# A change to a kernel

A Trainium2 kernel in raw Bass. Each change is traced through the code before it is run; then its result is given, and at the end why.

## The inputs

From the reference program:

~~~python
kernel_name = 'mk_adaln_ffn_d1_seqx_r4_936328'
_drawn_inputs = setup_inputs
def setup_inputs(seed: int=0):
    np.random.seed(seed)
    _w = jnp.asarray
    def _rec_inputs():
        import jax
        import jax.numpy as jnp
        _rk = jax.random.key(seed)
        x = -1.394e-06 + 0.9999 * jax.random.normal(jax.random.fold_in(_rk, 1), (16, 256, 512), jnp.float32)
        _lenS = 256 - jax.random.randint(jax.random.fold_in(_rk, 7), (16,), 0, max(1, 256 // 4) + 1, jnp.int32)
        _lenS2 = 256 - jax.random.randint(jax.random.fold_in(_rk, 8), (16,), 0, max(1, 256 // 4) + 1, jnp.int32)
        cond_2048 = -0.00499425 + 1.0058 * jax.random.normal(jax.random.fold_in(_rk, 11), (16, 512), jnp.float32)
        return (x, cond_2048)
    x, cond_2048 = _rec_inputs()
    def _L0_cond_setup():
        import jax, jax.numpy as jnp
        import numpy as np
        B, T, D = (16, 128, 512)
        key = jax.random.key(seed)
        k0, k1, k2, k3 = jax.random.split(key, 4)
        scale = 1.0 / np.sqrt(D)
        return {'initial_state': jax.random.normal(k0, (B, D), jnp.float32), 'inputs': jax.random.normal(k1, (B, T, D), jnp.float32), 'W_ih': jax.random.normal(k2, (D, 3 * D), jnp.float32) * scale, 'W_hh': jax.random.normal(k3, (D, 3 * D), jnp.float32) * scale, 'b_ih': jnp.zeros((3 * D,), jnp.float32), 'b_hh': jnp.zeros((3 * D,), jnp.float32)}
    _L0_cond_all = _L0_cond_setup()
    _L0_cond_in = {k: v for k, v in _L0_cond_all.items() if k in ('W_ih', 'W_hh', 'b_ih', 'b_hh')}
    del _L0_cond_all
    def _L0_ffn_setup():
        import jax, jax.numpy as jnp
        import numpy as np
        TOP_K = 2
        key = jax.random.key(seed)
        ks = jax.random.split(key, 5)
        B, T, D, E, H = (4, 512, 512, 8, 352)
        s = 1.0 / np.sqrt(D)
        sh = 1.0 / np.sqrt(H)
        return {'x': jax.random.normal(ks[0], (B, T, D), dtype=jnp.float32), 'Wg': jax.random.normal(ks[1], (E, D), dtype=jnp.float32) * s, 'W1': jax.random.normal(ks[2], (E, H, D), dtype=jnp.float32) * s, 'W2': jax.random.normal(ks[3], (E, H, D), dtype=jnp.float32) * s, 'W3': jax.random.normal(ks[4], (E, D, H), dtype=jnp.float32) * sh}
    _L0_ffn_all = _L0_ffn_setup()
    _L0_ffn_in = {k: v for k, v in _L0_ffn_all.items() if k in ('Wg', 'W1', 'W2', 'W3')}
    del _L0_ffn_all
    return {'x': x, 'cond_2048': cond_2048, 'L0_cond_W_ih': _L0_cond_in['W_ih'], 'L0_cond_W_hh': _L0_cond_in['W_hh'], 'L0_cond_b_ih': _L0_cond_in['b_ih'], 'L0_cond_b_hh': _L0_cond_in['b_hh'], 'L0_ffn_Wg': _L0_ffn_in['Wg'], 'L0_ffn_W1': _L0_ffn_in['W1'], 'L0_ffn_W2': _L0_ffn_in['W2'], 'L0_ffn_W3': _L0_ffn_in['W3']}
def setup_inputs(seed=0):
    import zlib
    import numpy as np
    out = dict(_drawn_inputs(seed))
    spreads = {'L0_cond_b_ih': (0.0, 0.1), 'L0_cond_b_hh': (0.0, 0.323)}
    factors = {'cond_2048': 3.616}
    for name, (base, spread) in spreads.items():
        noise = np.random.default_rng([zlib.crc32(name.encode()), seed]).standard_normal(out[name].shape)
        drawn = base * np.exp(spread * noise) if base else spread * noise
        out[name] = jnp.asarray(drawn.astype(out[name].dtype))
    for name, factor in factors.items():
        out[name] = (out[name] * factor).astype(out[name].dtype)
    return out
~~~

## The kernel

This version passes the check below. Parts that the changes do not touch are left out, as marked.

~~~python
import itertools
from collections import namedtuple
from contextlib import ExitStack
import concourse.bass as bass
from concourse import mybir
F32 = mybir.dt.float32
F32R = mybir.dt.float32r
F16 = mybir.dt.float16
I32 = mybir.dt.int32
U32 = mybir.dt.uint32
ALU = mybir.AluOpType
ACT = mybir.ActivationFunctionType
AX_X = mybir.AxisListType.X
RMAX = bass.bass_isa.ReduceOp.max
P = 128
def gru_moe_kernel(nc, x_feat, x_tok, h0_feat, w_hh, b_feat, w_gate, w_units, w_inproj, out):
    CHUNKS, _, K, CHUNK_TOK = x_feat.shape
    B = h0_feat.shape[2]
    D = K * P
    M = 3 * K
    E = w_gate.shape[2]
    UNITS = w_units.shape[0]
    HE = UNITS * P // E
    WI = w_inproj.shape[0]
    MW = M // WI
# ... lines 26 to 39 left out
    PARTS = ((0, 0), (0, 1), (1, 0))
    assert GS == 8 and E == 8 and HE == 352 and TILES == 71 and FULL == 57
    FIRST = 52
    CYCLE = 4
    MAIN_TILES = (T - FIRST) // CYCLE
    MAG_AT = ((-1, -1, 0), (1, 2, 6), (7, 8, 12), (13, 14, 18), (19, 20, 24), (25, 26, 30), (31, 32, 32),
              (41, 40, 39))
    HIGH_AT = tuple((6 * e + 3, 6 * e + 4, 6 * e + 5) for e in range(6)) + ((36, 37, 38), (44, 46, 48))
    ORDER = ((0, 1, 2),) * 6 + ((0, 2, 1), (1, 0, 2))
    LOW_AT = tuple(tuple((6 * e + 4 + 2 * i, 6 * e + 5 + 2 * i) for i in range(3)) for e in range(5))
# ... lines 50 to 55 stand in the diff
    OUT_ROWS = (64,) * 28 + (96,) * 24
    assert sum(OUT_ROWS) == NTOK and len(OUT_ROWS) == FIRST
    def base(j):
        return FIRST + CYCLE * j
    def stage(j):
        return (j + 7) // 2 if j < FULL else GROUPS
    BLOCKS = T // BS
    EARLY = 12
    HALF, GATE = M // 2, M // 3
    Batch = namedtuple("Batch", "block wide first last bank at")
    Taken = namedtuple("Taken", "block first last batch half at")
    WIDE = 7
    BATCHES = [Batch(0, 0, 0, HALF, 0, -1), Batch(0, 0, HALF, M, 1, -1)]
    for i in range(1, EARLY + 1):
        t = BS * (i - 1)
        if i % 2:
            BATCHES += [Batch(i, 0, 0, GATE, 1, t), Batch(i, 0, GATE, 2 * GATE, 1, t + 1),
                        Batch(i, 0, 2 * GATE, M, 0, t + 2)]
        else:
            BATCHES += [Batch(i, 0, s * M // BS, (s + 1) * M // BS, 1 - s % 2, t + s) for s in range(BS)]
    t = BS * EARLY
    BATCHES += [Batch(EARLY + 1, 0, 0, HALF, 1, t - 1), Batch(EARLY + 1, 0, HALF, M, 2, t)]
    for u in range(WIDE, UNITS_X):
        BATCHES += [Batch(2 * u, 1, s * M // BS, (s + 1) * M // BS, 2 * (s % 2), GS * u - at)
                    for s, at in enumerate((6, 5, 2, 1))]
    MADE = [sum(b.block <= i for b in BATCHES) for i in range(BLOCKS)]
    TAKEN = []
# ... lines 83 to 95 left out
    def batch_at(t):
        return [("G", n) for n, b in enumerate(BATCHES) if b.at == t and n > 1]
# ... lines 98 to 144 left out
    for b in main + tail:
# ... lines 146 to 155 left out
        elif b[0] == "G" and BATCHES[b[1]].bank == 1:
# ... lines 157 to 173 left out
    with ExitStack() as ctx:
        def sb(name, shape, dt=F32):
            return ctx.enter_context(nc.sbuf_tensor(name, shape, dt))
        def ps(name, shape, dt=F32):
            return ctx.enter_context(nc.psum_tensor(name, shape, dt))
        def sem(name):
            return ctx.enter_context(nc.semaphore(name))
# ... lines 181 to 186 left out
        whh = sb("whh", [P, 2, K, M * P], F16)
        bias = sb("bias", [P, 2, M])
        gi_bias = sb("gi_bias", [P, M])
# ... lines 190 to 198 left out
        wexp = sb("wexp", [P, E, WCOLS], F16)
        wih = sb("wih", [P, WI, 2, MW * K * P], F16)
        x_raw = sb("x_raw", [P, K, P])
        xs = sb("xs", [P, 2, K, P], F16)
        gi = sb("gi", [P, 3, M, BTOK])
# ... lines 204 to 207 left out
        mags = opening_part[:, 2 * K * E:2 * K * E + 12]
        spare = wexp[:].rearrange("p e n -> p (e n)").bitcast(F32)
        def place(slot, lo, hi):
            return spare[:, slot * SLOT + lo:slot * SLOT + hi]
        whh_raw = spare[:, 0:K * M * P].rearrange("p (k m) -> p k m", k=K)
        square = place(4, 0, 2 * P).rearrange("p (a b) -> p a b", a=2)
        filler = place(4, 2 * P, 2 * P + 2 * (DUMMY + 1))
        WORK = 4 * D
        work = sb("work", [P, WORK // 4 + 2 * HE + HB * P])
        cols = [0]
        def part(n):
            cols[0] += n
            return work[:, cols[0] - n:cols[0]]
        ysc_0 = part(D)
        sig = part(HE)
        hid = part(HE)
        hidT = part(HB * P).bitcast(F16).rearrange("p (c t) -> p c t", t=P)
# ... lines 225 to 230 stand in the diff
        xg = (xgt[:, 0:2 * D],) + tuple(late_slot(i) for i in range(4))
        xT = tuple(v.rearrange("p (c t) -> p c t", t=P) for v in (xgt[:, 2 * D:4 * D],
                                                                 *(late_slot(i) for i in range(4, 7))))
        ysc = (ysc_0,) + tuple(late_slot(i).bitcast(F32) for i in (7, 8))
        hidTs = (hidT,) + tuple(late_slot(i)[:, 0:2 * HB * P].rearrange("p (c t) -> p c t", t=P)
                                for i in (9, 10))
        hid16s = (hid16, late_slot(11)[:, 0:2 * HB * P].rearrange("p (i n) -> p i n", i=2))
        def x_slot(j):
            return 0 if j < MAIN_TILES else 1 + (j - MAIN_TILES) % 3
        def g_slot(j):
            return 0 if j < MAIN_TILES else 1 + (j - MAIN_TILES) % 4
        def t_slot(j):
            return 0 if j < MAIN_TILES else 1 + (j - MAIN_TILES) % 2
        def h_slot(j):
# ... lines 245 to 250 stand in the diff
        yscale = sb("yscale", [P, 2])
        xrow = sb("xrow", [P, 2 * D], F16)
        score = sb("score", [P, E])
        top = sb("top", [P, 8])
        top_i = sb("top_i", [P, 8], U32)
        top_f = sb("top_f", [P, 2])
        hot = sb("hot", [P, 2, E])
        pairs = sb("pairs", [P, E], F16)
        gap = sb("gap", [P, 1])
# ... lines 260 to 279 left out
        prep_bits = sb("prep_bits", [P, 3], I32)
        prep_exp = sb("prep_exp", [P, 3], F16)
# ... lines 282 to 287 left out
        wi_sum = sb("wi_sum", [P, WI])
        wi_most = sb("wi_most", [P, 1])
        wi_pw = sb("wi_pw", [P, 1])
        wi_sc = sb("wi_sc", [P, 1])
# ... lines 292 to 312 left out
        BATCH_BANKS = (gi_ps, b_ps, gi2_ps)
        GI_BATCHES = len(BATCHES)
        def route_ps(g):
            return a_ps if g < LAST else gi_ps
        small_loaded = sem("small_loaded")
        whh_loaded = [sem(f"whh_loaded_{k}") for k in range(K)]
        x_loaded = sem("x_loaded")
        wi_loaded = [sem(f"wi_loaded_{p}") for p in range(WI)]
        raw_loaded = [[sem(f"raw_loaded_{e}_{w}") for w in range(3)] for e in range(E)]
        filled = sem("filled")
# ... lines 323 to 328 stand in the diff
        whh_hi = sem("whh_hi")
        wi_mag = sem("wi_mag")
        h_measured = sem("h_measured")
        h_turned = sem("h_turned")
        h_topped = sem("h_topped")
        h_spread = sem("h_spread")
        wi_measured = sem("wi_measured")
        wi_turned = sem("wi_turned")
        wi_topped = sem("wi_topped")
        wi_spread = sem("wi_spread")
        wi_scaled = sem("wi_scaled")
        wi_hi = sem("wi_hi")
        wi_lo = sem("wi_lo")
# ... lines 342 to 350 left out
        prep_measured = sem("prep_measured")
# ... lines 352 to 395 left out
        SC_W, SC_H, SC_G, SC_PW, SC_PH, SC_PG, SC_IH, SC_INV, SC_GAP = range(9)
        SC_SEED, SC_MINUS = 10, 11
        bhn = bias[:, 1, 2 * K:M].unsqueeze(2).to_broadcast([P, K, B])
        def scale(i):
            return sc[:, i:i + 1]
# ... lines 401 to 405 left out
        def raw_in(e, w):
            if e == E - 1:
                return (place(7, RAW3, RAW3 + RAW2), place(7, 0, RAW2), work[:, 0:HB * D])[w]
            return place(RAW_SLOT[e], *((0, RAW2), (RAW2, RAW3), (RAW3, SLOT))[w])
# ... lines 410 to 415 left out
        def wi_raw(p):
            n = MW * K * P
            return spare[:, 2 * SLOT + p * n:2 * SLOT + (p + 1) * n]
# ... lines 419 to 424 left out
        ACT_HIGHS = 2
# ... lines 426 to 428 left out
        def _(sp):
# ... lines 430 to 434 left out
            def load_unit(e, w, i):
                got = raw_loaded[e][w]
                if w < 2:
                    up = raw_in(e, w).rearrange("p (k h) -> p k h", k=K)
                    u = e * HE // P + i
                    lo, hi = max(e * HE, u * P), min((e + 1) * HE, (u + 1) * P)
                    sp.dma_start(up[:, :, lo - e * HE:hi - e * HE],
                                 w_units[u][:, w * K * P:(w + 1) * K * P].rearrange("p (c h) -> p c h", h=P)
                                 [:, :, lo - u * P:hi - u * P]).then_inc(got, 16)
                    return
                rows = w_units.rearrange("u p n -> (u p) n")[:, 2 * K * P:3 * K * P]
                n = min(P, HE - i * P)
                sp.dma_start(raw_in(e, 2)[0:n, i * D:(i + 1) * D],
                             rows[e * HE + i * P:e * HE + i * P + n]).then_inc(got, 16)
            def load_units(e, w, lo=0, hi=None):
                units = range(RAW_DMAS[e][w] // 16)
# ... lines 451 to 456 stand in the diff
                            sp.wait_ge(prep_lo, lows(before, w))
                            load_units(e, w, 0, 2)
                        elif t == LOW_AT[before][i][1] + 2:
                            load_units(e, w, 2)
                if t == LAST_RAW_AT[2]:
                    load_units(E - 1, 2)
                elif t == LAST_RAW_AT[1]:
                    sp.wait_ge(prep_lo, lows(E - 2, 0))
                    load_units(E - 1, 1)
                elif t == LAST_RAW_AT[0]:
                    sp.wait_ge(prep_lo, lows(E - 2, 2))
                    load_units(E - 1, 0)
# ... lines 469 to 512 left out
                sp.wait_ge(rows_turned, 16 * (g + 1))
                sp.dma_start(h_tok[g * P:(g + 1) * P], xrow[:]).then_inc(h_stored, 16)
            load_x(0)
            sp.dma_start(h_now[:, 1], h0_feat).then_inc(small_loaded, 16)
            sp.dma_start(bias[:], b_feat).then_inc(small_loaded, 16)
            sp.dma_start(wg_raw[:], w_gate).then_inc(small_loaded, 16)
            for k in range(K):
                sp.dma_start(whh_raw[:, k], w_hh[:, k]).then_inc(whh_loaded[k], 16)
            for p in range(WI):
                sp.dma_start(wi_raw(p), w_inproj[p]).then_inc(wi_loaded[p], 16)
# ... lines 523 to 531 stand in the diff
                if t < FIRST:
                    sp.wait_ge(gh_ready, 3 * t + 1)
                if t % GS == (4 if t < LATE_X else 2) and t // GS + 2 < UNITS_X:
                    load_x(t // GS + 2)
                load_raw(t)
                if t % GS == 1 and t >= GS:
                    turn_rows(t // GS - 1)
                if t % GS == 3 and t >= GS:
                    store_rows(t // GS - 1)
                if t < FIRST:
# ... lines 542 to 561 left out
            turn_gathered(MAIN_TILES + 2)
            store_rows(LAST)
            turn_gathered(MAIN_TILES + 3)
            take_up(MAIN_TILES + 4)
            take_up(MAIN_TILES + 5)
            take_up(MAIN_TILES + 6)
            for j in range(MAIN_TILES + 4, TILES):
                turn_gathered(j)
                if j + 3 < TILES:
                    take_up(j + 3)
# ... lines 572 to 582 stand in the diff
                pool.wait_ge(h_stored, 16 * there)
                if j - 4 >= MAIN_TILES:
                    pool.wait_ge(gathered_turned[j % 4], 16 * (j // 4))
                elif j >= MAIN_TILES:
                    pool.wait_ge(gi_mm, GI_BATCHES)
                elif j:
                    pool.wait_ge(gathered_turned[(j - 1) % 4], 16 * ((j - 1) // 4 + 1))
                else:
                    pool.wait_ge(prep_mag, 3 * E)
                pool.indirect_dma_start(
# ... lines 593 to 595 left out
            def add_rows(j):
# ... lines 597 to 601 left out
                pool.indirect_dma_start(
                    out=out, out_offset=bass.IndirectOffsetOnAxis(ap=mt[:, j % RING, 0:1].bitcast(I32), axis=0),
                    in_=ysc[y_slot(j)], in_offset=None, compute_op=ALU.add,
# ... lines 605 to 614 left out
            def grow(g):
                grown = scan[:, 0, E + 1:2 * E + 1]
                if g < GROUPS:
                    pool.wait_ge(route_ops, route(g, "COUNT"))
                    chain(G.tensor_tensor(fill[:], fill[:], count[:], ALU.add))
                    chain(G.tensor_scalar(grown, fill[:], float(P), None, ALU.is_ge))
                    chain(G.tensor_scalar(done[:], grown, float(-P), None, ALU.mult))
                    chain(G.tensor_tensor(fill[:], fill[:], done[:], ALU.add))
                else:
                    chain(G.tensor_scalar(grown, fill[:], 0.0, None, ALU.is_gt))
                for i in range(3):
                    n = 1 << i
                    chain(G.tensor_tensor(scan[:, i + 1, E:2 * E], scan[:, i, E:2 * E],
                                          scan[:, i, E - n:2 * E - n], ALU.add))
                chain(G.tensor_tensor(ahead[:], row_no[:], tiles[:], ALU.subtract))
                chain(G.tensor_scalar(mine[:], scan[:, 3, E:2 * E], ahead[:, 0:1], None, ALU.is_equal))
                chain(G.tensor_tensor(mine[:], mine[:], grown, ALU.mult))
                chain(G.tensor_tensor(fold[:], mine[:], next_v[:], ALU.mult))
                for n in (4, 2, 1):
                    chain(G.tensor_tensor(fold[:, 0:n], fold[:, 0:n], fold[:, n:2 * n], ALU.add))
                chain(G.tensor_tensor(taken[:], taken[:], fold[:, 0:1], ALU.add))
                G.tensor_copy(tile_list[:, g:g + 1], taken[:]).then_inc(list_ready, 1)
                if g < GROUPS:
                    chain(G.tensor_tensor(tiles[:], tiles[:], scan[:, 3, 2 * E - 1:2 * E], ALU.add))
                    chain(G.tensor_tensor(tiles[:], tiles[:], scan[:, 0, 2 * E:2 * E + 1], ALU.add))
                    chain(G.tensor_tensor(next_v[:], next_v[:], grown, ALU.add))
            chain(G.memset(square[:, 0], 0.0))
            chain(G.memset(square[:, 1], 1.0))
            chain(G.iota(row_i[:], pattern=[[0, 1]], base=0, channel_multiplier=1))
            chain(G.affine_select(out=square[:, 0], in_=square[:, 0], compare_op=ALU.not_equal, fill=1.0,
                                  base=0, pattern=[[-1, P]], channel_multiplier=1))
            G.affine_select(out=square[:, 1], in_=square[:, 1], compare_op=ALU.is_gt, fill=0.0,
                            base=0, pattern=[[1, P]], channel_multiplier=-1).then_inc(consts, 1)
            chain(G.memset(filler[:], 0.0))
            chain(G.iota(filler[:].rearrange("p (n c) -> p n c", c=2)[:, :, 0:1].bitcast(I32),
                         pattern=[[0, DUMMY + 1], [0, 1]], base=NOBODY, channel_multiplier=0))
            pool.sem_inc(filled, 1)
            for raw in [raw_in(e, 2) for e in (0, 1, 2, 7)]:
                chain(G.memset(raw[HE - (HB - 1) * P:P, (HB - 1) * D:HB * D], 0.0))
            chain(G.memset(scan[:], 0.0))
            chain(G.memset(fill[:], 0.0))
            chain(G.memset(tiles[:], 0.0))
            chain(G.memset(taken[:], float(DUMMY)))
# ... lines 658 to 663 stand in the diff
                    gather(MAIN_TILES)
                    gather(MAIN_TILES + 1)
                for j in range(MAIN_TILES):
                    if t == base(j) - 3:
                        pool.wait_ge(gh_ready, behind_n(t))
                        gather(j)
                    elif t == base(j) + 8:
                        pool.wait_ge(gh_ready, behind_n(t))
                        add_rows(j)
                g, s = divmod(t - GS, GS)
# ... lines 674 to 700 left out
        def _(act):
            S = nc.scalar
            def x_magnitude(u):
# ... lines 704 to 708 left out
                S.activation(xrow[:, 0:K * P], x_raw[:].rearrange("p k t -> p (k t)"), ACT.Abs,
                             accum_out=x_sum[:]).then_inc(x_mag, 1)
            def x_high(u):
                act.wait_ge(x_scaled, u + 1)
                act.wait_ge(gi_mm, MADE[2 * u - 1])
                S.activation(xs[:, 0], x_raw[:], ACT.Copy, scale=x_sc[:]).then_inc(x_hi, 1)
            def wi_magnitude(p):
# ... lines 716 to 718 left out
                else:
                    act.wait_ge(whh_mag, K)
                S.activation(prep_junk, wi_raw(p), ACT.Abs, accum_out=wi_sum[:, p:p + 1]).then_inc(wi_mag, 1)
            def wi_high(p):
                act.wait_ge(wi_scaled, 1)
                S.activation(wih[:, p, 0], wi_raw(p), ACT.Copy, scale=wi_sc[:]).then_inc(wi_hi, 1)
            n_mag = [0]
            def measure(e, w):
                act.wait_ge(raw_loaded[e][w], RAW_DMAS[e][w])
                if e:
                    act.wait_ge(prep_measured, e + 1)
                if n_mag[0]:
                    act.wait_ge(prep_mag, n_mag[0])
                else:
                    act.wait_ge(wi_mag, WI)
                raw = raw_in(e, w)
                S.activation(xgt[:, 0:raw.shape[1]], raw, ACT.Abs, accum_out=prep_sum[:, w:w + 1]
                             ).then_inc(prep_mag, 1)
                n_mag[0] += 1
            def prep(t):
                for e in range(E):
                    for w in range(3):
                        if t == MAG_AT[e][w]:
                            measure(e, w)
                    if t in HIGH_AT[e]:
                        i = HIGH_AT[e].index(t)
                        w = ORDER[e][i]
                        act.wait_ge(prep_scale, e + 1)
                        if i == 0:
# ... lines 748 to 754 stand in the diff
                            act.wait_ge(prep_lo, lows(e - 1, w))
                        elif e == 7:
                            act.wait_ge(prep_lo, 6 * e + 2 * i)
                        S.activation(split_out(e, w, 0), raw_in(e, w), ACT.Copy,
                                     scale=prep_sc[:, e % 2, w:w + 1]).then_inc(prep_hi, 1)
            def seed(gh, values, seeded):
                S.activation(gh[:], values.unsqueeze(2).to_broadcast([P, K, 2, B]), ACT.Copy,
                             scale=scale(SC_SEED)).then_inc(seeded, 1)
            def gi_of(t, gate):
# ... lines 764 to 767 left out
            def gru_acts(t):
                act.wait_ge(gru_ops, gru(t, "R"))
                S.activation(rs[:], rpre[:], ACT.Sigmoid, scale=scale(SC_INV)).then_inc(sig_r, 1)
# ... lines 771 to 776 left out
                S.activation(nt[:], npre[:], ACT.Tanh).then_inc(tanh_n, 1)
                act.wait_ge(gru_ops, gru(t, "Z"))
                S.activation(zs[:], zpre[:], ACT.Sigmoid, scale=scale(SC_MINUS)).then_inc(sig_z, 1)
                if t + 1 < T:
                    seed(gz_ps, gi_of(t + 1, 1), z_seeded)
            def gate_sigmoid(j):
# ... lines 783 to 786 left out
                S.activation(sig[:], a_ps[:, 0:HE], ACT.Sigmoid, scale=inverse(j, 0)).then_inc(sig_a, 1)
            def magnitude(j):
                act.wait_ge(ffn_ops, ffn(j, "HID"))
                S.activation(mag_junk, hid[:], ACT.Abs, accum_out=asum[:, j % 2:j % 2 + 1]
                             ).then_inc(hid_mag, 1)
            def hidden_hi(j):
# ... lines 793 to 801 left out
                S.activation(hid16s[h_slot(j)][:, 0, 0:HE], hid[:], ACT.Copy, scale=hscale[:, 0:1]
                             ).then_inc(hid_hi, 1)
            def take_hidden(j):
# ... lines 805 to 811 left out
                S.copy(hidTs[t_slot(j)].rearrange("p c t -> p (c t)"), turned_ps[:, 0:2 * HB * P]
                       ).then_inc(tail_taken, 1)
            def take_y(j):
# ... lines 815 to 818 left out
                S.activation(ysc[y_slot(j)], y_ps[:], ACT.Copy, scale=yscale[:, j % 2:j % 2 + 1]
                             ).then_inc(y_taken, 1)
            def probabilities(g):
                act.wait_ge(route_ops, route(g, "GAP"))
                for i in range(2):
                    S.activation(meta_sb[:, g, i, 1:2], gap[:], ACT.Sigmoid,
                                 scale=sc[:, SC_GAP + i:SC_GAP + i + 1]).then_inc(probs, 1)
            act.wait_ge(setup, 1)
            S.activation(opening[:], iota_e[:, 0:1], ACT.Sigmoid)
            x_magnitude(0)
            for k in range(K):
# ... lines 830 to 836 stand in the diff
                S.activation(whh[:, 0, k], whh_raw[:, k], ACT.Copy, scale=scale(SC_W)).then_inc(whh_hi, 1)
# ... lines 838 to 847 stand in the diff
            act.wait_ge(gates_open, 1)
            seed(gr_ps, gi_of(0, 0), r_seeded)
            seed(gn_ps, bhn, n_seeded)
            seed(gz_ps, gi_of(0, 1), z_seeded)
            for t in range(T):
                gru_acts(t)
                if t % GS == 1 and t >= LATE_X and t // GS + 1 < UNITS_X:
                    x_high(t // GS + 1)
                j, s = divmod(t - FIRST, CYCLE)
                if j >= 0:
# ... lines 858 to 887 left out
        def _(dve):
            V = nc.vector
            n_setup = [0]
            def chain(ins):
                n_setup[0] += 1
                ins.then_inc(setup, 1)
                dve.wait_ge(setup, n_setup[0])
            def exponents(bits, exp, sums):
                chain(V.tensor_scalar(bits, sums.bitcast(I32), 0x7F800000, None, ALU.bitwise_and))
                return V.tensor_scalar(exp, bits, 2.0 ** -23, 87.0, ALU.mult, ALU.max)
            def largest(top, diag, turned, n):
                chain(V.tensor_reduce(top[0:n], turned, AX_X, ALU.max))
                return V.tensor_scalar(diag[0:n, 0:n], ident[0:n, 0:n], top[0:n, 0:1], None, ALU.mult)
            def scales(pw, s, spread):
                chain(V.tensor_scalar(pw.bitcast(I32), spread, 2.0 ** 23, None, ALU.mult))
                chain(V.tensor_scalar(s.bitcast(I32), spread, -(2.0 ** 23), float((127 + 14 + 127) << 23),
                                      ALU.mult, ALU.add))
            def x_measure(u):
# ... lines 906 to 908 left out
                exponents(x_bits[:], x_exp[:], x_sum[:]).then_inc(x_measured, 1)
# ... lines 910 to 914 left out
            def x_scale(u):
                dve.wait_ge(x_spread, u + 1)
                scales(x_pw[:], x_sc[:], X_SPREAD)
                if u:
                    chain(V.tensor_scalar(gi_inv[:, u % 2:u % 2 + 1], wi_pw[:], 2.0 ** -28, x_pw[:],
                                          ALU.mult, ALU.mult))
                dve.sem_inc(x_scaled, 1)
            def x_low(u):
                dve.wait_ge(x_hi, u + 1)
                V.scalar_tensor_tensor(out=xs[:, 1], in0=x_raw[:], scalar=x_sc[:], in1=xs[:, 0],
                                       op0=ALU.mult, op1=ALU.subtract).then_inc(x_lo, 1)
            def wi_scale():
                dve.wait_ge(wi_mag, WI)
                chain(V.tensor_reduce(wi_most[:], wi_sum[:], AX_X, ALU.max))
                exponents(prep_bits[:, 0:1], prep_exp[:, 0:1], wi_most[:]).then_inc(wi_measured, 1)
                dve.wait_ge(wi_turned, 1)
                largest(prep_top, prep_diag, TURNED[0:1], 1).then_inc(wi_topped, 1)
                dve.wait_ge(wi_spread, 1)
                scales(wi_pw[:], wi_sc[:], SPREAD[:, 0:1])
# ... lines 934 to 940 stand in the diff
                i, first, last, batch, half, _ = TAKEN[n]
                width = BTOK * (1 + BATCHES[batch].wide)
                made = BATCH_BANKS[BATCHES[batch].bank][:, 0:(last - first) * width]
                dve.wait_ge(gi_mm, batch + 1)
                V.scalar_tensor_tensor(
                    out=gi[:, i % 3, first:last],
                    in0=made.rearrange("p (m t) -> p m t", t=width)[:, :, half * BTOK:(half + 1) * BTOK],
                    scalar=gi_inv[:, i // 2 % 2:i // 2 % 2 + 1],
                    in1=gi_bias[:, first:last].unsqueeze(2).to_broadcast([P, last - first, BTOK]),
                    op0=ALU.mult, op1=ALU.add).then_inc(gi_taken, 1)
# ... lines 951 to 956 left out
            def low(e, i, w, part):
                half = raw_in(e, w).shape[1] // 2
                at = slice(part * half, (part + 1) * half)
                dve.wait_ge(prep_hi, 3 * e + i + 1)
                V.scalar_tensor_tensor(out=split_out(e, w, 1)[:, at], in0=raw_in(e, w)[:, at],
                                       scalar=prep_sc[:, e % 2, w:w + 1], in1=split_out(e, w, 0)[:, at],
                                       op0=ALU.mult, op1=ALU.subtract).then_inc(prep_lo, 1)
            def gru_step(t):
                now, new = t % 2, (t + 1) % 2
                i, at = t // BS, t % BS * B
                gi_n = gi[:, i % 3, 2 * K:M, at:at + B]
# ... lines 968 to 972 left out
                def halves(dst, gh):
                    op(V.tensor_reduce(dst, gh[:].rearrange("p k a b -> p k b a"), AX_X, ALU.add))
# ... lines 975 to 981 left out
                op(V.tensor_tensor(rh[:], rs[:], hn[:], ALU.mult))
                after("R_HN")
                if t % BS == 0:
                    dve.wait_ge(gi_taken, taken_upto(i, M))
                op(V.scalar_tensor_tensor(out=npre[:], in0=rh[:], scalar=scale(SC_INV), in1=gi_n,
                                          op0=ALU.mult, op1=ALU.add))
# ... lines 988 to 991 left out
                op(V.scalar_tensor_tensor(out=nmh[:], in0=nt[:], scalar=scale(SC_H), in1=h_now[:, now],
                                          op0=ALU.mult, op1=ALU.subtract))
# ... lines 994 to 997 left out
                op(V.tensor_tensor(znh[:], zs[:], nmh[:], ALU.mult))
                after("Z_NH")
                for dst in (parts[:, :, 0], h_now[:, new]):
                    op(V.tensor_tensor(dst, h_now[:, now], znh[:], ALU.add))
                after("H_NEW")
                op(V.tensor_tensor(parts[:, :, 1], h_now[:, new], parts[:, :, 0], ALU.subtract))
            def expert_measure(e):
                dve.wait_ge(prep_mag, 3 * (e + 1))
                exponents(prep_bits[:], prep_exp[:], prep_sum[:]).then_inc(prep_measured, 1)
# ... lines 1007 to 1016 left out
            def expert_table(e):
                V.tensor_scalar(etab[:, e, 0:2], prep_pw[:, 0:2], 2.0 ** -14, scale(SC_IH),
                                ALU.mult, ALU.mult).then_inc(etab_made, 1)
                V.tensor_scalar(etab[:, e, 2:4], prep_pw[:, 2:3].to_broadcast([P, 2]), 2.0 ** -28, None,
                                ALU.mult).then_inc(etab_made, 1)
# ... lines 1022 to 1062 left out
            def rank_scores(g):
                dve.wait_ge(score_mm, g + 1)
                route_op(g, "SCORE", V.tensor_reduce(
                    score[:], route_ps(g)[:, 0:2 * E].rearrange("p (e h) -> p e h", h=2), AX_X, ALU.add))
# ... lines 1067 to 1077 left out
            def pair(g):
                dve.wait_ge(route_ops, route(g, "HOT_1"))
                route_op(g, "PAIRS", V.tensor_tensor(pairs[:], hot[:, 0], hot[:, 1], ALU.add), False)
                if g:
                    dve.wait_ge(probs, 2 * g)
                route_op(g, "GAP", V.tensor_tensor(gap[:], top[:, 0:1], top[:, 1:2], ALU.subtract), False)
# ... lines 1084 to 1088 left out
            def take_ranks(g):
                dve.wait_ge(rank_mm, g + 1)
                route_op(g, "RANK", V.tensor_tensor(rank[:], route_ps(g)[:, 0:E], base_e[:], ALU.add), False)
# ... lines 1092 to 1094 left out
            def positions(g):
                dve.wait_ge(route_ops, route(g, "COUNT"))
                route_op(g, "PICK", V.tensor_tensor(pick[:], hot[:], rank[:].unsqueeze(1).to_broadcast([P, 2, E]),
                                                    ALU.mult))
                route_op(g, "POS", V.tensor_reduce(pos[:], pick[:], AX_X, ALU.add))
# ... lines 1100 to 1102 left out
                route_op(g, "BASE", V.tensor_tensor(base_e[:], base_e[:], count[:], ALU.add))
# ... lines 1104 to 1106 left out
            def gate(j):
                dve.wait_ge(sig_a, j + 1)
                ffn_op(j, "GATE", V.scalar_tensor_tensor(out=hid[:], in0=a_ps[:, 0:HE], scalar=inverse(j, 0),
                                                         in1=sig[:], op0=ALU.mult, op1=ALU.mult))
            def hidden(j):
                dve.wait_ge(b_mm, j + 1)
                ffn_op(j, "HID", V.scalar_tensor_tensor(out=hid[:], in0=b_ps[:, 0:HE], scalar=inverse(j, 1),
                                                        in1=hid[:], op0=ALU.mult, op1=ALU.mult))
            def hidden_scale(j):
# ... lines 1116 to 1120 left out
                ffn_op(j, "UP_SCALE", V.tensor_scalar(hscale[:].bitcast(I32), hexp[:].bitcast(I32), -1.0,
                                                      float((127 + 14 + 127) << 23), ALU.mult, ALU.add))
                if j >= 2:
                    dve.wait_ge(y_taken, j - 1)
                ffn_op(j, "DOWN_SCALE", V.tensor_scalar(yscale[:, j % 2:j % 2 + 1], hexp[:],
                                                        mt[:, j % RING, 1:2], inverse(j, 2), ALU.mult, ALU.mult))
            def hidden_lo(j):
                dve.wait_ge(hid_hi, j + 1)
                half = hid16s[h_slot(j)]
                ffn_op(j, "HID_LO", V.scalar_tensor_tensor(out=half[:, 1, 0:HE], in0=hid[:], scalar=hscale[:, 0:1],
                                                           in1=half[:, 0, 0:HE], op0=ALU.mult, op1=ALU.subtract))
            for e in range(E):
                chain(V.memset(iota_e[:, e:e + 1], float(e)))
            chain(V.tensor_scalar(base_e[:], iota_e[:], float(CAP), None, ALU.mult))
            chain(V.tensor_scalar(next_v[:], iota_e[:], float(SLOTS), float(DUMMY), ALU.mult, ALU.subtract))
# ... lines 1136 to 1143 left out
            chain(V.tensor_reduce(mags[:, 5:6], h_now[:, 1].rearrange("p k b -> p (k b)"), AX_X, ALU.max,
                                  apply_absolute_value=True))
            chain(V.tensor_reduce(mags[:, 6:7], wg_raw[:].rearrange("p k e -> p (k e)"), AX_X, ALU.max,
                                  apply_absolute_value=True))
            chain(V.tensor_scalar(mags[:, 5:6], mags[:, 5:6], 1.0, None, ALU.max))
            x_measure(0)
            chain(V.tensor_copy(gi_bias[:], bias[:, 0]))
            chain(V.tensor_tensor(gi_bias[:, 0:2 * K], bias[:, 0, 0:2 * K], bias[:, 1, 0:2 * K], ALU.add))
            x_largest(0)
            x_scale(0)
            exponents(prep_bits[:, 0:2], prep_exp[:, 0:2], mags[:, 5:7]).then_inc(h_measured, 1)
            V.tensor_scalar(xs[:, 0], x_raw[:], x_sc[:], None, ALU.mult).then_inc(x_hi, 1)
            dve.wait_ge(h_turned, 1)
            largest(prep_top, prep_diag, TURNED[0:2], 2).then_inc(h_topped, 1)
            x_low(0)
            dve.wait_ge(h_spread, 1)
            scales(sc[:, SC_PH:SC_PG + 1], sc[:, SC_H:SC_G + 1], SPREAD[:, 0:2])
            chain(V.tensor_scalar(scale(SC_IH), scale(SC_PH), 2.0 ** -14, None, ALU.mult))
            chain(V.tensor_scalar(h_now[:, 0], h_now[:, 1], scale(SC_H), None, ALU.mult))
            first = h_parts(2 * GS - 1)
            chain(V.tensor_copy(first[:, :, 0], h_now[:, 0]))
            chain(V.tensor_tensor(first[:, :, 1], h_now[:, 0], first[:, :, 0], ALU.subtract))
            chain(V.tensor_scalar(scale(SC_GAP), scale(SC_PG), 2.0 ** -14, scale(SC_IH), ALU.mult, ALU.mult))
            chain(V.tensor_scalar(scale(SC_GAP + 1), scale(SC_GAP), -1.0, None, ALU.mult))
# ... lines 1168 to 1176 stand in the diff
            scales(scale(SC_PW), scale(SC_W), SPREAD[:, 0:1])
# ... lines 1178 to 1184 stand in the diff
                                             in1=whh[:, 0, k], op0=ALU.mult, op1=ALU.subtract))
# ... lines 1186 to 1192 stand in the diff
            chain(V.tensor_scalar(scale(SC_MINUS), scale(SC_INV), -1.0, None, ALU.mult))
            assert n_setup[0] == N_SETUP, n_setup
            take_batch(0)
            take_batch(1)
            for t in range(T):
                gru_step(t)
                if t >= BS * EARLY:
                    for n in taken_at(t):
                        take_batch(n)
# ... lines 1202 to 1238 left out
        def _(pe):
            def recur(t):
# ... lines 1241 to 1244 left out
                for j in range(K):
                    for k in range(K):
                        pe.matmul(gr_ps[:, j, 0], whh[:, 1, k, j * P:(j + 1) * P], h[:, k, 0],
# ... lines 1248 to 1250 left out
                for j in range(K):
                    for k in range(K):
                        mm = pe.matmul(gr_ps[:, j], whh[:, 0, k, j * P:(j + 1) * P], h[:, k],
                                       start=False, stop=True, skip_group_check=True)
                mm.then_inc(gh_ready, 1)
                for dst, first, seeded in ((gn_ps, 2 * K, n_seeded), (gz_ps, K, z_seeded)):
                    pe.wait_ge(seeded, t + 1)
                    for j in range(K):
                        m = first + j
                        for k in range(K):
                            for i in range(2):
                                mm = pe.matmul(dst[:, j], whh[:, i, k, m * P:(m + 1) * P], h[:, k],
                                               start=False, stop=True, skip_group_check=True)
                    mm.then_inc(gh_ready, 1)
            def project(n):
# ... lines 1266 to 1268 left out
                if bank_taken(n, bank):
                    pe.wait_ge(gi_taken, bank_taken(n, bank))
                if n > 1 and bank == 1 and B_BEFORE_BATCH[n]:
                    pe.wait_ge(ffn_ops, ffn(B_BEFORE_BATCH[n] - 1, "HID"))
                if n == 0:
                    pe.wait_ge(x_scaled, 1)
                elif n > 1 and not bank and (i + 1) // 2 < UNITS_X:
                    pe.wait_ge(x_scaled, (i + 1) // 2 + 1)
                at = i % 2 * BTOK
# ... lines 1278 to 1284 stand in the diff
                                           wih[:, p, w_part, (b * K + k) * P:(b * K + k + 1) * P],
                                           xs[:, x_part, k, at:at + width],
                                           start=(c == 0 and k == 0), stop=(c == 2 and k == K - 1))
                mm.then_inc(gi_mm, 1)
            experts = {}
            def expert_of(j):
                g = stage(j)
                pe.wait_ge(list_ready, g + 1)
                v = pe.value_load(tile_list[j:j + 1, g:g + 1], min_val=0, max_val=DUMMY)
                experts[j] = (v >> 5) & 7
# ... lines 1295 to 1359 left out
            def turn_exponents(e):
                pe.wait_ge(prep_measured, e + 2)
                if e > 0:
                    pe.wait_ge(prep_scale, e)
                pe.matmul(TURNED, prep_exp[:], ident[:], start=True, stop=True).then_inc(prep_turned, 1)
# ... lines 1365 to 1410 left out
            pe.matmul(TURNED[0:2], prep_exp[:, 0:2], ident[:], start=True, stop=True).then_inc(h_turned, 1)
            pe.wait_ge(h_topped, 1)
            pe.matmul(SPREAD[:, 0:2], ones[0:2, :], prep_diag[0:2, 0:2], start=True, stop=True).then_inc(h_spread, 1)
            pe.wait_ge(prep_measured, 1)
            pe.matmul(TURNED[0:1], prep_exp[:, 0:1], ident[:], start=True, stop=True).then_inc(prep_turned, 1)
            pe.wait_ge(prep_topped, 1)
            pe.matmul(SPREAD[:, 0:1], ones[0:1, :], prep_diag[0:1, 0:1], start=True, stop=True).then_inc(prep_spread, 1)
            pe.wait_ge(wi_measured, 1)
            pe.matmul(TURNED[0:1], prep_exp[:, 0:1], ident[:], start=True, stop=True).then_inc(wi_turned, 1)
            pe.wait_ge(wi_topped, 1)
            pe.matmul(SPREAD[:, 0:1], ones[0:1, :], prep_diag[0:1, 0:1], start=True, stop=True).then_inc(wi_spread, 1)
            for _ in range(10):
                pe.matmul(b_ps[:], ident[:], whh[:, 0, 0, 0:512], start=True, stop=True)
# ... lines 1424 to 1429 stand in the diff
                    run(work)
            for work in tail:
                run(work)
def kernel(x, cond_2048, L0_cond_W_ih, L0_cond_W_hh, L0_cond_b_ih, L0_cond_b_hh,
           L0_ffn_Wg, L0_ffn_W1, L0_ffn_W2, L0_ffn_W3):
    import numpy as np
    import concourse.bacc as bacc
    from concourse import mybir as mb
    from concourse.bass_utils import run_bass_kernel_spmd
    x = np.asarray(x)
    B, T, D = x.shape
    K, M = D // P, 3 * D // P
    E, H, _ = np.asarray(L0_ffn_W1).shape
    STEPS, WI = 32, 4
# ... lines 1444 to 1454 left out
    w_inproj = np.ascontiguousarray(
        w_ih.reshape(K, P, WI, M // WI, P).transpose(2, 1, 3, 0, 4)).reshape(WI, P, -1)
    b_feat = np.ascontiguousarray(
        np.stack([np.asarray(L0_cond_b_ih), np.asarray(L0_cond_b_hh)]).reshape(2, M, P).transpose(2, 0, 1))
# ... lines 1459 to 1469 left out
    args = [nc.dram_tensor(f"in_{n}", a.shape, mb.dt.from_np(a.dtype), kind="ExternalInput").ap()
# ... lines 1471 to 1475 left out
~~~

## The check

Each version is built for the chip and then run in the instruction-level simulator with its race detector on. The run must end, and the outputs must be finite and agree with the reference within bounds. A version can fail by a data race, a semaphore race, a deadlock, NaN or inf, wrong values, a read of memory that it has not written, or a refusal by the build. The simulator fills memory that was never written with NaN and refuses most reads of bytes that still belong to an earlier tile. The race detector takes semaphore waits and drains, with what follows from them, as order. Queue order serves between TensorE's matmuls and transposes, except in the row-tile case below; on another engine it does not order a compute instruction's write after an earlier compute instruction's read, whatever the distance. It also counts as data races, when nothing orders them, two engines on one PSUM bank and 32-partition quadrant, reads included; two matmuls from different row tiles of one tiling mode into one bank and quadrant; and two Pool instructions in which different Q7 cores both read or both write the same 16 partitions, the cores being counted from each operand's start partition. A wait on an engine's compute instruction covers its earlier compute instructions. Most reads of SBUF or PSUM bytes last written under another tensor's name are refused, padding included.

## Change 1, to the kernel above

~~~diff
--- before.py
+++ after.py
@@ -50,6 +50,8 @@
     LOW_AT += (((34, 34), (35, 35), (36, 36)), ((37, 37), (38, 38), (39, 39)), ((45, 45), (47, 47), (49, 49)))
     RAW_SLOT = (7, 5, 6, 7, 5, 6, 7, 7)
     RAW_AFTER = {3: 0, 4: 1, 5: 2, 6: 3}
+    FIRST_RAW = {0: ((1, 2, 0, None),), 1: ((2, 0, 0, 2),), 2: ((2, 0, 2, None),), 3: ((2, 1, 0, 2),),
+                 4: ((2, 1, 2, None),), 5: ((2, 2, 0, None),)}
     LAST_RAW_AT = (39, 38, 20)
     def lows(e, w):
         return 6 * e + 2 * (ORDER[e].index(w) + 1)
@@ -225,6 +227,7 @@
         mag_junk = sig.bitcast(F16)[:, 0:HE]
         hid16 = sb("hid16", [P, 2, HB * P], F16)
         prep_junk = xgt[:, 0:MW * K * P]
+        prep_scaled = place(7, 0, MW * K * P)
         late = wih[:].rearrange("p a b n -> p (a b n)")
         def late_slot(i):
             return late[:, 2 * D * i:2 * D * (i + 1)]
@@ -245,6 +248,7 @@
             return 0 if j < MAIN_TILES else (j - MAIN_TILES) % 2
         def y_slot(j):
             return 0 if j < MAIN_TILES else (j + 1 - MAIN_TILES) % 3
+        scaled = prep_scaled
         asum = sb("asum", [P, 2])
         hexp = sb("hexp", [P, 1])
         hscale = sb("hscale", [P, 1])
@@ -323,6 +327,8 @@
         meta_filled = sem("meta_filled")
         out_ready = sem("out_ready")
         consts = sem("consts")
+        pool_scaled = sem("pool_scaled")
+        pool_low = sem("pool_low")
         setup = sem("setup")
         whh_mag = sem("whh_mag")
         whh_scaled = sem("whh_scaled")
@@ -451,6 +457,8 @@
                 for i in units[lo:hi]:
                     load_unit(e, w, i)
             def load_raw(t):
+                for e, w, lo, hi in FIRST_RAW.get(t, ()):
+                    load_units(e, w, lo, hi)
                 for e, before in RAW_AFTER.items():
                     for i, w in enumerate(ORDER[before]):
                         if t == LOW_AT[before][i][1] + 1:
@@ -523,9 +531,8 @@
             sp.wait_ge(wi_loaded[WI - 1], 16)
             load_x(1)
             sp.wait_ge(consts, 2)
-            for e in range(3):
-                for w in range(3):
-                    load_units(e, w)
+            for e, w in ((0, 0), (0, 1), (0, 2), (1, 0), (1, 1)):
+                load_units(e, w)
             sp.wait_ge(filled, 1)
             sp.dma_start(meta.rearrange("(p n) c -> p (n c)", p=P), filler[:]).then_inc(meta_filled, 16)
             for t in range(T):
@@ -572,11 +579,16 @@
         @block.gpsimd
         def _(pool):
             G = nc.gpsimd
-            n_list = [0]
+            n_list, n_scaled = [0], [0]
             def chain(ins):
                 n_list[0] += 1
                 ins.then_inc(list_ops, 1)
                 pool.wait_ge(list_ops, n_list[0])
+            def spare_low(out, raw, high, s):
+                G.tensor_scalar(scaled[:, 0:raw.shape[1]], raw, s, None, ALU.mult).then_inc(pool_scaled, 1)
+                n_scaled[0] += 1
+                pool.wait_ge(pool_scaled, n_scaled[0])
+                return G.tensor_tensor(out, scaled[:, 0:raw.shape[1]], high, ALU.subtract)
             def gather(j):
                 pool.wait_ge(mt_loaded[j % RING], 16 * (j // RING + 1))
                 there = min(stage(j), LAST) + 1
@@ -658,6 +670,12 @@
             chain(G.iota(meta_sb[:, :, :, 0:1].rearrange("p g i c -> p g (i c)").bitcast(I32),
                          pattern=[[P, GROUPS], [0, 2]], base=0, channel_multiplier=1))
             pool.sem_inc(consts, 1)
+            pool.wait_ge(whh_hi, 1)
+            spare_low(whh[:, 1, 0], whh_raw[:, 0], whh[:, 0, 0], scale(SC_W)).then_inc(pool_low, 1)
+            pool.wait_ge(wi_scaled, 1)
+            pool.wait_ge(wi_hi, 1)
+            pool.wait_ge(pool_low, 1)
+            spare_low(wih[:, WI - 1, 1], wi_raw(WI - 1), wih[:, WI - 1, 0], wi_sc[:]).then_inc(pool_low, 1)
             for t in range(T):
                 if t == T - 4:
                     pool.wait_ge(gh_ready, behind_n(t))
@@ -748,7 +766,8 @@
                             if e == 0:
                                 act.wait_ge(setup, N_SETUP)
                             elif e == 2:
-                                act.wait_ge(wi_lo, WI)
+                                act.wait_ge(wi_lo, WI - 1)
+                                act.wait_ge(pool_low, 2)
                             elif e == 4:
                                 act.wait_ge(meta_filled, 16)
                         if e in (5, 6):
@@ -830,7 +849,9 @@
                 act.wait_ge(whh_loaded[k], 16)
                 if k:
                     act.wait_ge(whh_mag, k)
-                S.activation(prep_junk, whh_raw[:, k], ACT.Abs, accum_out=mags[:, k:k + 1]).then_inc(whh_mag, 1)
+                half = M * P if k < K - 1 else M * P // 2
+                S.activation(prep_junk[:, 0:half], whh_raw[:, k, 0:half], ACT.Abs, accum_out=mags[:, k:k + 1]
+                             ).then_inc(whh_mag, 1)
             wi_magnitude(0)
             act.wait_ge(whh_scaled, 1)
             for k in range(ACT_HIGHS):
@@ -838,10 +859,9 @@
                 wi_magnitude(k + 1)
             for p in range(ACT_HIGHS + 1, WI):
                 wi_magnitude(p)
-            for p in range(1, WI - 1):
+            for p in (WI - 1, *range(1, WI - 1)):
                 wi_high(p)
             measure(0, 0)
-            wi_high(WI - 1)
             x_magnitude(1)
             measure(0, 1)
             act.wait_ge(setup, N_SETUP)
@@ -934,7 +954,7 @@
                 dve.sem_inc(wi_scaled, 1)
             def wi_low(p):
                 if p:
-                    dve.wait_ge(wi_hi, p)
+                    dve.wait_ge(wi_hi, p + 1)
                 V.scalar_tensor_tensor(out=wih[:, p, 1], in0=wi_raw(p), scalar=wi_sc[:], in1=wih[:, p, 0],
                                        op0=ALU.mult, op1=ALU.subtract).then_inc(wi_lo, 1)
             def take_batch(n):
@@ -1168,9 +1188,12 @@
             chain(V.tensor_scalar(wg_scaled[:], wg_raw[:], scale(SC_G), None, ALU.mult))
             chain(V.tensor_copy(wg[:, :, :, 0], wg_scaled[:]))
             chain(V.tensor_tensor(wg[:, :, :, 1], wg_scaled[:], wg[:, :, :, 0], ALU.subtract))
+            dve.wait_ge(whh_loaded[K - 1], 16)
+            chain(V.tensor_reduce(mags[:, 4:5], whh_raw[:, K - 1, M * P // 2:M * P], AX_X, ALU.add,
+                                  apply_absolute_value=True))
             dve.wait_ge(whh_mag, K)
-            chain(V.tensor_reduce(mags[:, 4:5], mags[:, 0:4], AX_X, ALU.add))
-            exponents(prep_bits[:, 0:1], prep_exp[:, 0:1], mags[:, 4:5]).then_inc(prep_measured, 1)
+            chain(V.tensor_reduce(mags[:, 7:8], mags[:, 0:5], AX_X, ALU.add))
+            exponents(prep_bits[:, 0:1], prep_exp[:, 0:1], mags[:, 7:8]).then_inc(prep_measured, 1)
             dve.wait_ge(prep_turned, 1)
             largest(prep_top, prep_diag, TURNED[0:1], 1).then_inc(prep_topped, 1)
             dve.wait_ge(prep_spread, 1)
@@ -1178,7 +1201,7 @@
             dve.sem_inc(whh_scaled, 1)
             for k in range(ACT_HIGHS, K):
                 chain(V.tensor_scalar(whh[:, 0, k], whh_raw[:, k], scale(SC_W), None, ALU.mult))
-            for k in (*range(ACT_HIGHS, K), *range(ACT_HIGHS)):
+            for k in (*range(ACT_HIGHS, K), *range(1, ACT_HIGHS)):
                 if k < ACT_HIGHS:
                     dve.wait_ge(whh_hi, k + 1)
                 chain(V.scalar_tensor_tensor(out=whh[:, 1, k], in0=whh_raw[:, k], scalar=scale(SC_W),
@@ -1186,7 +1209,7 @@
             chain(V.tensor_scalar(scale(SC_INV), scale(SC_PW), 2.0 ** -14, scale(SC_IH), ALU.mult, ALU.mult))
             wi_scale()
             chain(V.tensor_scalar(wih[:, 0, 0], wi_raw(0), wi_sc[:], None, ALU.mult))
-            for p in range(WI):
+            for p in range(WI - 1):
                 wi_low(p)
             chain(V.tensor_scalar(gi_inv[:, 0:1], wi_pw[:], 2.0 ** -28, x_pw[:], ALU.mult, ALU.mult))
             chain(V.tensor_scalar(scale(SC_SEED), scale(SC_W), 0.5, scale(SC_H), ALU.mult, ALU.mult))
@@ -1278,7 +1301,10 @@
                 for m in range(first, last):
                     p, b = divmod(m, MW)
                     if n < 2 and b == 0:
-                        pe.wait_ge(wi_lo, p + 1)
+                        if p < WI - 1:
+                            pe.wait_ge(wi_lo, p + 1)
+                        else:
+                            pe.wait_ge(pool_low, 2)
                     for c, (x_part, w_part) in enumerate(PARTS):
                         for k in range(K):
                             mm = pe.matmul(BATCH_BANKS[bank][:, (m - first) * width:(m - first + 1) * width],
@@ -1424,6 +1450,7 @@
             for n in range(2):
                 project(n)
             pe.wait_ge(setup, N_SETUP)
+            pe.wait_ge(pool_low, 1)
             for t in range(T):
                 recur(t)
                 for work in blocks(t):
~~~

### Trace

1. The hunks, in order:
- `FIRST_RAW`: a table of raw expert loads keyed on t.
- `prep_scaled = place(7, 0, MW * K * P)`, with `scaled = prep_scaled`: a new fp32 view in `spare`, that is in `wexp`.
- Semaphores `pool_scaled` and `pool_low`.
- `load_raw(t)`: issues the `FIRST_RAW` entries.
- SP prologue: loads (0,0), (0,1), (0,2), (1,0), (1,1) instead of nine pieces.
- Pool: `spare_low` and its counter; two calls after `pool.sem_inc(consts, 1)`.
- ACT `prep`: e == 2 waits `wi_lo` 3 and `pool_low` 2.
- ACT: the last whh magnitude covers 768 of 1536 columns; `wi_high` order becomes 3, 1, 2.
- DVE: `wi_low(p)` waits `wi_hi` p + 1.
- DVE: a new reduce into `mags[:, 4:5]`, the total into column 7; the whh low for k = 0 goes, and the wi low for p = 3 goes.
- PE: p = 3 waits `pool_low` 2; before the recurrence, `pool_low` 1.

2. `FIRST_RAW` against the consumers. The removed pieces are (1,2), (2,0), (2,1), (2,2). The table issues (1,2) at t = 0, (2,0) at t = 1 and 2, (2,1) at t = 3 and 4, (2,2) at t = 5. Slices `0:2` and `2:None` cover every unit once, so `raw_loaded[e][w]` reaches the same total. The readers measure (1,2) at t = 6 and expert 2 at 7, 8, 12, each after `RAW_DMAS[e][w]`. Does the recurrence at t = 0 to 5 need those pieces? `MAG_AT[1]` is (1, 2, 6): t = 1 and 2 use (1,0) and (1,1), both in the prologue. No cycle arises. The Pool memsets of the `raw_in(e, 2)` padding precede the second `consts` increment, which SP waits for. Closed.

3. Setup count. `chain` adds 1 to `n_setup`. Added: the half reduce, +1. Removed: the k = 0 whh low, since `(*range(2, 4), *range(1, 2))` gives 2, 3, 1, so -1. The total reduce replaces the old one. The wi lows increment `wi_lo`, not `setup`. Net zero, so `assert n_setup[0] == N_SETUP` holds as before.

4. Magnitudes. ACT fills columns 0 to 3, with column 3 holding the sum over 768 columns; DVE writes column 4 after `whh_loaded[K - 1]` 16. `chain` waits on it, `whh_mag` K orders the ACT columns, and `mags[:, 0:5]` then sums five written columns. Column 7 lies inside the 12 columns of `mags` and was not one of 5:7, which the h and gate magnitudes use. The sum is again of all |whh|. Closed.

5. `wi_hi` order. ACT emits p = 3, 1, 2, making counts 1, 2, 3. `wi_low(1)` waits 2, `wi_low(2)` waits 3: right. Pool waits `wi_hi` 1 for p = 3: right. `wi_low(0)` uses DVE's own high, chained. `wi_lo` ends at 3; PE waits p + 1 for p below 3 and ACT waits 3. Each is reachable.

6. Pool's first call. `pool.wait_ge(whh_hi, 1)` covers ACT's k = 0 high, which itself followed `whh_scaled` 1, so `scale(SC_W)` and `whh_raw[:, 0]` are ready. The first instruction writes 1536 fp32 of `scaled`, `pool_scaled` 1 is awaited, and the subtract writes `whh[:, 1, 0]`. All operands are SBUF, legal for GpSimd. The second call waits `pool_low` 1 before rewriting `scaled`, covering the earlier read, then waits `pool_scaled` 2. PE reads `whh[:, 1, 0]` only after `pool_low` 1, and `wih[:, 3, 1]` only after `pool_low` 2. Pool against itself and PE is ordered.

7. Reuse of the sources. `whh_raw` begins at spare column 0, where expert 0's output goes. Can ACT's first expert high at t = 3 overtake Pool's read of `whh_raw[:, 0]`? The GRU steps before it depend on PE, which passed `pool_low` 1. Closed. `wi_raw(3)` starts at `2 * SLOT + 4608`. With RAW2 = 4·352 = 1408 and a third piece of 3·512 = 1536, SLOT is 4352, so that source sits in slot 3. The e == 2 wait on `pool_low` 2 comes before experts 2 and 3 are written. Closed.

8. Who else owns the bytes of `scaled`? `prep_scaled` is `place(7, 0, 1536)`: columns `7 * SLOT + 0` to `7 * SLOT + 1536`. `RAW_SLOT = (7, 5, 6, 7, 5, 6, 7, 7)` gives expert 0 slot 7, so `raw_in(0, 0)` is `place(7, 0, RAW2)`, columns 0 to 1408 of the same slot, and `raw_in(0, 1)` is `place(7, RAW2, RAW3)`, starting at 1408. The scratch overlaps all of the first and the first 128 columns of the second. Whatever value SLOT has, both regions start at `7 * SLOT`.

9. Is there an order between these? SP does `sp.wait_ge(consts, 2)` and then `load_units(e, w)` for (0, 0). Pool raises `consts` to 2 in `pool.sem_inc(consts, 1)` before both calls of `spare_low`. So the SP wait orders the loads after Pool's constants, not after Pool's scratch work. `pool_scaled` is awaited only by Pool; `pool_low` is awaited by Pool, by ACT at e == 2 and by PE, never by SP in the printed lines.
Could the reverse order hold, with Pool after the load? Pool awaits `whh_hi`, `wi_scaled`, `wi_hi` and `pool_low`. ACT's first wait on `raw_loaded[0][0]` is in `measure(0, 0)`, which stands after all `wi_high` calls, so `wi_hi` 1 says nothing about the load. DVE's `wi_scale` waits `wi_mag`, also before it.

10. The body of `load_x` is left out. Could `load_x(1)` delay SP beyond Pool? It refills `x_raw`, whose last use in unit 0 is `x_low(0)`; DVE issues that before the whh scale even exists. Nothing printed ties it to Pool's low parts, and the new semaphores are absent from it in the diff.

11. Consequences. SP's DMAs write slot 7 while Pool writes and reads `scaled` there. If the load lands first, Pool replaces expert 0's W1 by scaled recurrence weights. ACT's `measure(0, 0)` then reads those bytes with only `raw_loaded` as order, unordered with Pool's writes of the second call too. If the load lands between Pool's two instructions, the low parts are spoilt. Even a harmless timing leaves the accesses unordered: in the printed lines SP waits for none of Pool's scratch work before these loads, and Pool waits on no completion semaphore of theirs.

12. The remaining waits form no cycle: Pool depends on ACT and DVE prologue work, and PE and ACT's e == 2 depend on Pool. No deadlock is visible. Operands are legal and no buffer grows. Wrong expert weights are possible, but the unordered writes to slot 7 exist on every schedule and come in the prologue. The forecast is a data race between Pool's `scaled` accesses and the expert 0 loads and reads.

Verdict before the run: it fails with a data race (chance of passing: 4 in 100).

### Result

The version failed with a data race.

~~~text
RaceCondition: Single-core race (core 0)
WRITE(wexp) without proper synchronization with prior op WRITE(wexp) which is Pool instruction #22, but this WRITE is only synchronized with Pool instructions through #21. The current op is SDMA packets on HWDGE queue of SP (qSPDynamicHW) engines 0,1,2,3,4,5,6,7,8,9,10,11,12,13,14,15 (#13 on engine 0).
Prior Instruction I-3200 :  PL TensorScalarPtr wait:S[whh_hi]>=1 out=[dt.float32@wexp_set+30464:[[34816, 128], [1, 1536]]] in=[dt.float32@wexp_set:[[34816, 128], [1, 1536]], dt.float32@sc_set:[[12, 128], [1, 1]]] op0=AluOpType.mult reverse0=False op1=AluOpType.bypass reverse1=False apply_transpose=False is_tensor_scalar_addr=False is_scalar_tensor_tensor=False is_tensor_tensor_scan=False negate_second_output=False  update:S[pool_scaled]++1
Current Instruction I-68 :  SP DMACopy wait:S[consts]>=2 out=[dt.float32@wexp_set+30464:[[34816, 128], [352, 4], [1, 128]]] in=[dt.float32@in_w_units_set:[[1536, 128], [128, 4], [1, 128]]] queue=qSPDynamicHW mode=Copy oob_is_err=True cce_op=AluOpType.bypass single_packet=False ant_dge_precooked=True  update:S[raw_loaded_0_0]+=16
~~~

## Trying a fix

Steps 8 and 9 found it: Pool #22 (I-3200) writes `scaled` at 30464 = 7 * 4352, and SP's I-68 loads expert 0 there after only `consts` 2. `scaled` needs unloaded columns; `FIRST_RAW` leaves slot 6 idle until t = 1.

~~~diff
--- before.py
+++ after.py
@@ -228,5 +228,5 @@
         hid16 = sb("hid16", [P, 2, HB * P], F16)
         prep_junk = xgt[:, 0:MW * K * P]
-        prep_scaled = place(7, 0, MW * K * P)
+        prep_scaled = place(6, 0, MW * K * P)
         late = wih[:].rearrange("p a b n -> p (a b n)")
         def late_slot(i):
~~~

Slot 6 first receives expert 2 at t = 1, after `gh_ready` 4. PE reaches that only past `project(1)`, which waits `pool_low` 2, so both scratch uses are over. Columns 0 to 1536 miss the padding memset of `raw_in(2, 2)`, which starts at 2816 or later. No count or size changes. Left is a use of slot 6 in an omitted line, or a second race hidden behind the first; both seem unlikely. Chance of passing: 90 in 100.

The patched version passed the check.

The run confirms the reasoning on slot 6: the data race is gone and the outputs agree; the patched version was not run on a chip. The patch cures the fault by separating the addresses and adds no wait. The existing chain from `pool_low` 2 through PE to `gh_ready` 4 orders expert 2's first load behind the scratch. It gives up no part of the change.

## Why change 1 failed

The deciding rule is the check's: a semaphore wait orders only what the increments behind it cover, and two unordered writes to the same bytes are a race. Before the change DVE made these low parts without scratch, so no engine wrote expert 0's bytes while SP loaded them.

A chip is exposed too: the Trainium skill's DMA page gives a kernel author the completion semaphore as the sign that a DMA's data has landed, Pool waits on none for this load, and SP waits for none of Pool's scratch work before it. If the load lands before either scratch write, `measure(0, 0)` can take scaled recurrence or projection weights as expert 0's, and the split, which PE's wait for `pool_low` 2 puts after both scratch uses, can take scaled projection weights (not run).

The trace in hindsight. Steps 8 and 9 decided it, and both hold: the shared start of the scratch and `raw_in(0, 0)`, and a `consts` 2 raised before `spare_low`. The message also confirms the SLOT that step 7 derived.

Step 10 rested partly on the left-out body of `load_x`; the result settles that doubt, since SP's load is not ordered after Pool's scratch write. Damage to expert 0's values, in step 11, remains not run. The patched version keeps the deferred loads, the reordered `wi_hi` and the setup count, so the closings of steps 2, 3 and 5 stand.

To carry over. When a change adds scratch inside a reused buffer, list every other access to the same bytes and check, for each use of the scratch, that the waits put each load, with the reads of its data, either before that use's first write or after its last read. A wait for an earlier increment by the scratch's engine does not do that.
